# Split of the weight-square sums between the Scalar and Vector engines in the weight-quantisation prologue

A Trainium2 kernel in raw Bass, reviewed for correctness before it was run.

## The reference

~~~python
import numpy as np
import jax
import jax.numpy as jnp
def _softmax(x, axis=-1):
    return jax.nn.softmax(x, axis=axis)
def _gelu(x):
    return jax.nn.gelu(x, approximate=True)
def _silu(x):
    return jax.nn.silu(x)
def _sigmoid(x):
    return jax.nn.sigmoid(x)
def _layernorm(x, axis=-1, eps=1e-05):
    m = jnp.mean(x, axis=axis, keepdims=True)
    v = jnp.var(x, axis=axis, keepdims=True)
    return (x - m) / jnp.sqrt(v + eps)
def _scatter_add(tgt, idx, src, axis=0):
    return tgt.at[idx].add(src)
def _segment_sum(src, seg, n):
    return jax.ops.segment_sum(src, seg, n)
kernel_name = 'mk_metaformer_d1_conv_nchw2048_r4_c02cf1'
def setup_inputs(seed: int=0):
    np.random.seed(seed)
    _w = jnp.asarray
    def _rec_inputs():
        import jax
        import jax.numpy as jnp
        _gk = jax.random.key(seed)
        x = -0.0002221 + 1 * jax.random.normal(jax.random.fold_in(_gk, 1), (16, 512, 24, 8), jnp.float32)
        return x
    x = _rec_inputs()
    def _L0_conv_setup():
        import jax, jax.numpy as jnp
        from jax import lax
        import numpy as np
        B, C, H, W = (16, 512, 24, 8)
        CR = C // 8
        key = jax.random.key(seed)
        k1, k2, k3, k4 = jax.random.split(key, 4)
        x = jax.random.normal(k1, (B, C, H, W), dtype=jnp.float32)
        fc1_w = jax.random.normal(k2, (CR, C), dtype=jnp.float32) * (1.0 / np.sqrt(C))
        fc2_w = jax.random.normal(k3, (C, CR), dtype=jnp.float32) * (1.0 / np.sqrt(CR))
        sa_w = jax.random.normal(k4, (1, 2, 7, 7), dtype=jnp.float32) * 0.1
        return {'x': x, 'fc1_w': fc1_w, 'fc2_w': fc2_w, 'sa_w': sa_w}
    _L0_conv_all = _L0_conv_setup()
    _L0_conv_in = {k: v for k, v in _L0_conv_all.items() if k in ('fc1_w', 'fc2_w', 'sa_w')}
    del _L0_conv_all
    def _L0_ffn_setup():
        import jax, jax.numpy as jnp
        import numpy as np
        EPS = 1e-05
        def _bitlinear(x, w):
            rms = jax.lax.rsqrt(jnp.maximum(jnp.mean(w * w), EPS))
            w_quant = jnp.clip(jnp.round(w * rms), -1.0, 1.0) / rms
            w_quant = jax.lax.stop_gradient(w_quant - w) + w
            scale = 127.0 / jnp.maximum(jnp.max(jnp.abs(x), axis=-1, keepdims=True), EPS)
            x_quant = jnp.clip(jnp.round(x * scale), -128.0, 127.0) / scale
            x_quant = jax.lax.stop_gradient(x_quant - x) + x
            return jnp.einsum('bsd,fd->bsf', x_quant, w_quant)
        key = jax.random.key(seed)
        k1, k2, k3 = jax.random.split(key, 3)
        n_embd, d_ff = (512, 2048)
        B, S = (4, 512)
        x = jax.random.normal(k1, (B, S, n_embd), dtype=jnp.float32)
        w1 = jax.random.normal(k2, (d_ff, n_embd), dtype=jnp.float32) * 0.02
        w2 = jax.random.normal(k3, (n_embd, d_ff), dtype=jnp.float32) * 0.02
        return {'x': x, 'w1': w1, 'w2': w2}
    _L0_ffn_all = _L0_ffn_setup()
    _L0_ffn_in = {k: v for k, v in _L0_ffn_all.items() if k in ('w1', 'w2')}
    del _L0_ffn_all
    return {'x': x, 'L0_conv_fc1_w': _L0_conv_in['fc1_w'], 'L0_conv_fc2_w': _L0_conv_in['fc2_w'], 'L0_conv_sa_w': _L0_conv_in['sa_w'], 'L0_ffn_w1': _L0_ffn_in['w1'], 'L0_ffn_w2': _L0_ffn_in['w2']}
def reference(x, L0_conv_fc1_w, L0_conv_fc2_w, L0_conv_sa_w, L0_ffn_w1, L0_ffn_w2):
    import jax
    import jax.numpy as jnp
    def _L0_conv_ref(x, fc1_w, fc2_w, sa_w):
        import jax, jax.numpy as jnp
        from jax import lax
        import numpy as np
        B, C, H, W = (16, 512, 24, 8)
        CR = C // 8
        avg = jnp.mean(x, axis=(2, 3))
        mx = jnp.max(x, axis=(2, 3))
        def mlp(v):
            return jax.nn.relu(v @ fc1_w.T) @ fc2_w.T
        ca = jax.nn.sigmoid(mlp(avg) + mlp(mx))
        x = x * ca[:, :, None, None]
        avg_s = jnp.mean(x, axis=1, keepdims=True)
        max_s = jnp.max(x, axis=1, keepdims=True)
        s = jnp.concatenate([avg_s, max_s], axis=1)
        s = lax.conv_general_dilated(s, sa_w, window_strides=(1, 1), padding=[(3, 3), (3, 3)], dimension_numbers=('NCHW', 'OIHW', 'NCHW'))
        return x * jax.nn.sigmoid(s)
    def _L0_ffn_ref(x, w1, w2):
        import jax, jax.numpy as jnp
        import numpy as np
        EPS = 1e-05
        def _bitlinear(x, w):
            rms = jax.lax.rsqrt(jnp.maximum(jnp.mean(w * w), EPS))
            w_quant = jnp.clip(jnp.round(w * rms), -1.0, 1.0) / rms
            w_quant = jax.lax.stop_gradient(w_quant - w) + w
            scale = 127.0 / jnp.maximum(jnp.max(jnp.abs(x), axis=-1, keepdims=True), EPS)
            x_quant = jnp.clip(jnp.round(x * scale), -128.0, 127.0) / scale
            x_quant = jax.lax.stop_gradient(x_quant - x) + x
            return jnp.einsum('bsd,fd->bsf', x_quant, w_quant)
        h = _bitlinear(x, w1)
        h = jax.nn.gelu(h, approximate=False)
        out = _bitlinear(h, w2)
        return out
    def _gn(v, G=32, eps=1e-05):
        B_, C_, H_, W_ = v.shape
        g = v.reshape(B_, G, C_ // G, H_, W_)
        m = jnp.mean(g, axis=(2, 3, 4), keepdims=True)
        s = jnp.var(g, axis=(2, 3, 4), keepdims=True)
        return ((g - m) / jnp.sqrt(s + eps)).reshape(v.shape)
    def _ln_c(v, eps=1e-06):
        m = jnp.mean(v, axis=1, keepdims=True)
        s = jnp.var(v, axis=1, keepdims=True)
        return (v - m) / jnp.sqrt(s + eps)
    def _ln_t(v, eps=1e-05):
        m = jnp.mean(v, axis=-1, keepdims=True)
        s = jnp.var(v, axis=-1, keepdims=True)
        return (v - m) / jnp.sqrt(s + eps)
    def _to_tokens(v):
        B_, C_, H_, W_ = v.shape
        return v.reshape(B_, C_, H_ * W_).transpose(0, 2, 1)
    def _from_tokens(t, like):
        B_, C_, H_, W_ = like.shape
        return t.transpose(0, 2, 1).reshape(B_, C_, H_, W_)
    x = x + _L0_conv_ref(_ln_c(x), L0_conv_fc1_w, L0_conv_fc2_w, L0_conv_sa_w)
    t = _to_tokens(x)
    t = t + _L0_ffn_ref(_ln_t(t), L0_ffn_w1, L0_ffn_w2)
    x = _from_tokens(t, x)
    return x
_drawn_inputs = setup_inputs
def setup_inputs(seed=0):
    import zlib
    import numpy as np
    out = dict(_drawn_inputs(seed))
    spreads = {}
    factors = {}
    for name, (base, spread) in spreads.items():
        noise = np.random.default_rng([zlib.crc32(name.encode()), seed]).standard_normal(out[name].shape)
        drawn = base * np.exp(spread * noise) if base else spread * noise
        out[name] = jnp.asarray(drawn.astype(out[name].dtype))
    for name, factor in factors.items():
        out[name] = (out[name] * factor).astype(out[name].dtype)
    return out
~~~

## The kernel before

This version passed the check below.

Parts that the change does not touch are left out, as marked.

~~~python
import concourse.bass as bass
from concourse import mybir
from contextlib import ExitStack
def metaformer_kernel(nc, x, fc1_w, fc2_w, sa_w, w1, w2, out):
    f32, f16, bf16 = mybir.dt.float32, mybir.dt.float16, mybir.dt.bfloat16
    ALU, ACT, AX = mybir.AluOpType, mybir.ActivationFunctionType, mybir.AxisListType
    B, C, H, W = x.shape
    F = w1.shape[0]
    J = fc1_w.shape[0]
    KS = sa_w.shape[2]
    HALO = KS // 2
    P = 128
    IMG = H * W
    TOK = 2 * IMG
    NT = TOK // P
    NC = C // P
    NF = F // P
    FB = F // 512
    NP = B // 2
    ROWS = P // W
    SPLIT = IMG - P
    EPS = 1e-5
    LN_EPS1, LN_EPS2 = 1e-6, 1e-5
    F16_ZERO = 1536.0
    MAGIC = 1.5 * 2 ** 23 + 0x6600
    x_v = x.rearrange("b (k p) h w -> b p k (h w)", p=P)
    out_v = out.rearrange("b (k p) h w -> b p k (h w)", p=P)
    ctx = ExitStack()
    with ctx:
        def sb(name, shape, dt=f32):
            return ctx.enter_context(nc.sbuf_tensor(name, shape, dt))
        def pb(name, shape, dt=f32):
            return ctx.enter_context(nc.psum_tensor(name, shape, dt))
        def sem(name):
            return ctx.enter_context(nc.semaphore(name))
        w1_room = sb("w1_room", [P, NF * C])
        w1_raw = w1_room[:, :].rearrange("p (k c) -> p k c", c=C)
        w2_raw = sb("w2_raw", [P, NC, F])
        w1T = sb("w1T", [P, NC, F], f16)
        w2T = sb("w2T", [P, NF, C], f16)
        fc1_raw = sb("fc1_raw", [J, C])
        fc2_raw = sb("fc2_raw", [P, NC, J])
        fc1T = sb("fc1T", [P, NC, J])
        fc2T = sb("fc2T", [J, C])
        w_sq = sb("w_sq", [P, 2, 4])
        w_sum = sb("w_sum", [P, 2])
        w_ms = sb("w_ms", [P, 2])
        w_rms = sb("w_rms", [P, 2])
        w_unit = sb("w_unit", [P, 2])
        inv_n = sb("inv_n", [P, P])
        half_pow = sb("half_pow", [P, NT])
        id32 = sb("id32", [P, P])
        id16 = sb("id16", [P, P], f16)
        idb = sb("idb", [P, P], bf16)
        TAPS = KS * W
        DIAG0 = P
        diagonal = sb("diagonal", [TAPS, DIAG0 + TAPS + P], bf16)
        taps_rev = sb("taps_rev", [TAPS, 2, W])
        taps = sb("taps", [TAPS, 2, W])
        taps_r1 = sb("taps_r1", [TAPS, 2, W])
        taps_split = sb("taps_split", [TAPS, 3, 2, W], bf16)
        band = sb("band", [P, 3, 2, 3 * ROWS, W], bf16)
        band_mid = sb("band_mid", [P, 3, 2, ROWS, W], bf16)
        img_pick = sb("img_pick", [6, TOK], bf16)
        x_in = [sb(f"x_in{i}", [P, NC, TOK]) for i in range(2)]
        xt = [sb(f"xt{i}", [P, NT, C]) for i in range(2)]
        v1 = sb("v1", [P, NT, C])
        pv = [sb(f"pv{i}", [P, NT, C]) for i in range(2)]
        t = [sb(f"t{i}", [P, NT, C]) for i in range(2)]
        cen = [sb(f"cen{i}", [P, C]) for i in range(2)]
        xq = [sb(f"xq{i}", [P, NT, NC, P], f16) for i in range(2)]
        g = [w1_room[:, i * F:(i + 1) * F] for i in range(2)]
        hq = [sb(f"hq{i}", [P, NF, P], f16) for i in range(2)]
        res = [sb(f"res{i}", [P, C]) for i in range(2)]
        out_sb = [w1_room[:, 2 * F + i * NC * TOK:2 * F + (i + 1) * NC * TOK].rearrange("p (k t) -> p k t", k=NC)
                  for i in range(2)]
        junk = sb("junk", [P, F], bf16)
        junk_v = sb("junk_v", [P, F], bf16)
        junk_p = sb("junk_p", [P, C], bf16)
        junk_m = sb("junk_m", [P, 2, IMG], bf16)
        sharp_bias = sb("sharp_bias", [P, 1])
        st1 = sb("st1", [P, NT, 6])
        mv1 = sb("mv1", [P, NT, 2])
        minus_mean = sb("minus_mean", [P, NT])
        ve1 = sb("ve1", [P, NT])
        rs1 = sb("rs1", [P, NT])
        pooled = sb("pooled", [P, NC, 4])
        stat_r1 = sb("stat_r1", [P, NT, 2])
        stat_split = sb("stat_split", [P, NT, 2, 3], bf16)
        conv_sum = sb("conv_sum", [P, NT])
        hid_r = sb("hid_r", [J, 4])
        hid = sb("hid", [J, 2])
        ca_tanh = sb("ca_tanh", [P, NC, 2])
        ca = sb("ca", [P, NC, 2])
        ca_r1 = sb("ca_r1", [P, NC, 2])
        ca_split = sb("ca_split", [P, NC, 2, 3], bf16)
        caT = sb("caT", [6, C], bf16)
        ch_stat = [sb(f"ch_stat{i}", [P, NT, 2]) for i in range(2)]
        sg_tanh = [sb(f"sg_tanh{i}", [P, NT]) for i in range(2)]
        sg = [sb(f"sg{i}", [P, NT]) for i in range(2)]
        st2 = sb("st2", [P, 6])
        mv2 = [sb(f"mv2_{i}", [P, 2]) for i in range(2)]
        ve2 = sb("ve2", [P, 1])
        rs2 = [sb(f"rs2_{i}", [P, 1]) for i in range(2)]
        amax1 = sb("amax1", [P, 1])
        lim1 = sb("lim1", [P, 1])
        rec1 = sb("rec1", [P, 1])
        q1 = [sb(f"q1_{i}", [P, 1]) for i in range(2)]
        s1 = [sb(f"s1_{i}", [P, NT]) for i in range(2)]
        amax2 = sb("amax2", [P, 2])
        lim2 = sb("lim2", [P, 1])
        lim127 = sb("lim127", [P, 1])
        q2 = [sb(f"q2_{i}", [P, 1]) for i in range(2)]
        s2 = [sb(f"s2_{i}", [P, 1]) for i in range(2)]
        ps_h = [pb(f"ps_h{i}", [P, 512]) for i in range(2)]
        ps_t = [pb(f"ps_t{i}", [P, 1024], f16) for i in range(2)]
        ps_o = pb("ps_o", [P, 512])
        front = [pb(f"front{i}", [P, 512]) for i in range(2)]
        small = pb("small", [P, 512])
        front16 = [b[:, :].bitcast(f16) for b in front]
        h_start = [ps_h[0][:, :], ps_h[1][:, :], ps_h[0][:, :], ps_h[1][:, :]]
        h_loop = [ps_h[0][:, :], ps_h[1][:, :], ps_t[1][:, :].bitcast(f32), ps_h[0][:, :]]
        fc1_ps = small[0:J, 16:20]
        fc2_ps = small[:, 32:32 + 2 * NC].rearrange("p (k i) -> p k i", i=2)
        conv_ps = small[:, 48:48 + 3 * NT].rearrange("p (o j) -> p o j", j=3)
        ms_ps = ps_o[:, 4 * P - 2:4 * P]
        ROW_COLS = 3 * 2 * W
        BAND_ROWS = ROWS + 2 * HALO
        PER_BANK = 512 // ROW_COLS
        band_ps = [(0, PER_BANK, ps_h[0][:, 0:PER_BANK * ROW_COLS]),
                   (PER_BANK, PER_BANK, ps_h[1][:, 0:PER_BANK * ROW_COLS]),
                   (2 * PER_BANK, BAND_ROWS - 2 * PER_BANK,
                    small[:, 256:256 + (BAND_ROWS - 2 * PER_BANK) * ROW_COLS])]
        caT_ps = small[:, 128:128 + C // 2].bitcast(bf16)
        x_loaded = [sem(f"x_loaded{i}") for i in range(2)]
        w1_loaded = [sem(f"w1_loaded{i}") for i in range(4)]
        w2_loaded = [sem(f"w2_loaded{i}") for i in range(4)]
        fc_loaded = sem("fc_loaded")
        taps_loaded = sem("taps_loaded")
        out_stored = [sem(f"out_stored{i}") for i in range(2)]
        consts_ready = sem("consts_ready")
        masks_ready = sem("masks_ready")
        taps_zeroed = sem("taps_zeroed")
        band_zeroed = sem("band_zeroed")
        fc_turned = sem("fc_turned")
        fc_ready = sem("fc_ready")
        taps_turned = sem("taps_turned")
        taps_ready = sem("taps_ready")
        w_clipped = sem("w_clipped")
        band_placed = sem("band_placed")
        band_ready = sem("band_ready")
        squares_done = sem("squares_done")
        w_sum_ready = sem("w_sum_ready")
        ms_ready = sem("ms_ready")
        w_ms_ready = sem("w_ms_ready")
        w_rms_ready = sem("w_rms_ready")
        w_even_rounded = sem("w_even_rounded")
        w_odd_rounded = sem("w_odd_rounded")
        w_turned = sem("w_turned")
        w_copied_s = sem("w_copied_s")
        w_copied_v = sem("w_copied_v")
        w_unit_ready = sem("w_unit_ready")
        vector_step = sem("vector_step")
        pool_step = sem("pool_step")
        waits_passed = sem("waits_passed")
        x_turned = sem("x_turned")
        xt_ready = sem("xt_ready")
        stats1_ready = sem("stats1_ready")
        normed = sem("normed")
        v1_turned = sem("v1_turned")
        max_ready = sem("max_ready")
        mean_ready = sem("mean_ready")
        stat_ready = sem("stat_ready")
        conv_sum_ready = sem("conv_sum_ready")
        fc1_done = sem("fc1_done")
        hid_ready = sem("hid_ready")
        fc2_done = sem("fc2_done")
        ca_tanh_ready = sem("ca_tanh_ready")
        ca_ready = sem("ca_ready")
        ca_turned = sem("ca_turned")
        caT_ready = sem("caT_ready")
        ca_spread = sem("ca_spread")
        scaled = sem("scaled")
        summed = sem("summed")
        conv_done = sem("conv_done")
        sg_tanh_ready = sem("sg_tanh_ready")
        stats2_ready = sem("stats2_ready")
        rs2_ready = sem("rs2_ready")
        q1_ready = sem("q1_ready")
        cen_rounded = sem("cen_rounded")
        xq_turned = sem("xq_turned")
        xq_ready = sem("xq_ready")
        h_done = sem("h_done")
        g_ready = sem("g_ready")
        q2_ready = sem("q2_ready")
        g_rounded = sem("g_rounded")
        h_turned = sem("h_turned")
        hq_ready = sem("hq_ready")
        o_done = sem("o_done")
        res_ready = sem("res_ready")
        res_turned = sem("res_turned")
        out_ready = sem("out_ready")
        block = ctx.enter_context(nc.Block())
        class Pair:
            def __init__(self, j, c):
                self.j, self.c, self.par = j, c, c % 2
            def at(self, k, more=0):
                return self.j * (2 * k) + (k * self.c + more)
            def half(self, k, more=0):
                return self.j * k + (k * (self.c // 2) + more)
            def plus(self, d):
                return Pair(self.j, self.c + d)
        class Tile:
            def __init__(self, pair, s):
                self.pair, self.s = pair.plus(s // NT), s % NT
                self.par = (self.pair.par * NT + self.s) % 2
            def at(self, k=1, more=0):
                return self.pair.at(NT * k, self.s * k + more)
        SQUARES_BY_VECTOR = [(2,), (2, 3)]
        BY_VECTOR = [(1, 3), (1, 5)]
        BY_SCALAR = [[n for n in range(8) if n not in BY_VECTOR[k]] for k in range(2)]
        def copied(k, n):
            for semaphore, banks in ((w_copied_v, BY_VECTOR), (w_copied_s, BY_SCALAR)):
                if n in banks[k]:
                    return semaphore, k * len(banks[0]) + banks[k].index(n) + 1
        def wait(eng, semaphore, value):
            if not isinstance(value, int) or value > 0:
                eng.wait_ge(semaphore, value)
        def weight_block(k, n, m):
            return (m // 2, 2 * n + m % 2) if k == 0 else (n // 2, n % 2 * 8 + m)
        def weight_dst(k, n):
            if k == 0:
                return w1T[:, :, 2 * n * P:(2 * n + 2) * P]
            return w2T[:, n % 2 * 8:(n % 2 + 1) * 8, tile_cols(n // 2)]
        def weight_src(k, n):
            return ps_t[n % 2][:, :].rearrange("p (a b) -> p a b", b=2 * P if k == 0 else P)
        def quarter(k, raw, i):
            return raw[:, 4 * i:4 * i + 4, :] if k == 0 else raw[:, i, :]
        OUT_BANK, V1_BANK, XQ_BANK, X_BANK, CA_BANK = [0, 1, 0], [1, 0, 0, 0], [1, 1, 0], [0, 1, 1], [0, 1, 1]
        TURN = 2 * (NT * (7 + 5 + 1) + 9)
        def wait_all(eng, pairs):
            for semaphore, value in pairs:
                wait(eng, semaphore, value)
        def steady(eng):
            eng.sem_inc(waits_passed, 1)
        def low_halves(ap):
            return ap.bitcast(f16).rearrange("p (c two) -> p c two", two=2)[:, :, 0]
        def tile_cols(s):
            return slice(s * P, (s + 1) * P)
        @block.sync
        def _(sp):
            def load_x(pair, source=None):
                wait(sp, x_turned, pair.at(NT, -NT))
                for i in range(2):
                    src = x_v[pair.at(2, i) if source is None else source * 2 + i]
                    sp.dma_start(x_in[pair.par][:, :, i * IMG:(i + 1) * IMG], src).then_inc(x_loaded[pair.par], 16)
            def store_out(pair):
                for i in range(2):
                    wait(sp, out_ready, pair.at(NT, 2 + i))
                    sp.dma_start(out_v[pair.at(2, i)], out_sb[pair.par][:, :, i * IMG:(i + 1) * IMG]).then_inc(out_stored[pair.par], 16)
            for par in range(2):
                sp.sem_inc(out_stored[par], 32)
            sp.wait_ge(taps_zeroed, 1)
            for wi in range(W):
                first = max(0, wi + HALO - (W - 1))
                last = min(KS - 1, wi + HALO)
                slot = (W - 1) - (wi + HALO - first)
                sp.dma_start(taps_rev[wi:TAPS:W, :, slot:slot + last - first + 1],
                             sa_w[0, :, :, first:last + 1].rearrange("c d k -> d c k")).then_inc(taps_loaded, 16)
            w1_v = w1.rearrange("(k p) c -> p k c", p=P)
            w2_v = w2.rearrange("(k p) f -> p k f", p=P)
            for i in range(4):
                sp.dma_start(w1_raw[:, 4 * i:4 * i + 4, :], w1_v[:, 4 * i:4 * i + 4, :]).then_inc(w1_loaded[i], 16)
            load_x(Pair(0, 1))
            for i in range(4):
                sp.dma_start(w2_raw[:, i, :], w2_v[:, i, :]).then_inc(w2_loaded[i], 16)
            load_x(Pair(0, 2))
            with sp.Fori(0, 2) as j:
                load_x(Pair(j, 3))
                store_out(Pair(j, 0))
                load_x(Pair(j, 4))
                store_out(Pair(j, 1))
            load_x(Pair(0, 7))
            store_out(Pair(0, 4))
            load_x(Pair(0, 8), source=NP - 2)
            store_out(Pair(0, 5))
            store_out(Pair(0, 6))
            store_out(Pair(0, 7))
            for par in range(2):
                sp.wait_ge(out_stored[par], 32 * NP // 2 + 32)
        @block.gpsimd
        def _(pool):
            made = [0]
            def step(ins):
                made[0] += 1
                ins.then_inc(pool_step, 1)
            pool.memset(taps_rev[:, :, :], 0.0).then_inc(taps_zeroed, 1)
            for m in (id32, id16, idb):
                step(pool.memset(m[:, :], 0.0))
            step(pool.memset(diagonal[:, :], 0.0))
            step(pool.memset(img_pick[:, :], 1.0))
            step(pool.memset(half_pow[:, :], -0.5))
            pool.wait_ge(pool_step, made[0])
            for m in (id32, id16, idb):
                pool.affine_select(out=m[:, :], in_=m[:, :], compare_op=ALU.not_equal, fill=1.0, base=0,
                                   pattern=[[-1, P]], channel_multiplier=1).then_inc(consts_ready, 1)
            pool.affine_select(out=diagonal[:, :], in_=diagonal[:, :], compare_op=ALU.not_equal, fill=1.0,
                               base=-DIAG0, pattern=[[1, DIAG0 + TAPS + P]],
                               channel_multiplier=-1).then_inc(consts_ready, 1)
            pool.affine_select(out=img_pick[:, 0:IMG], in_=img_pick[:, 0:IMG], compare_op=ALU.is_ge, fill=0.0,
                               base=2, pattern=[[0, IMG]], channel_multiplier=-1).then_inc(consts_ready, 1)
            pool.affine_select(out=img_pick[:, IMG:TOK], in_=img_pick[:, IMG:TOK], compare_op=ALU.is_ge, fill=0.0,
                               base=-3, pattern=[[0, IMG]], channel_multiplier=1).then_inc(consts_ready, 1)
            pool.memset(band[:, :, :, :, :], 0.0).then_inc(band_zeroed, 1)
            pool.memset(band_mid[:, :, :, :, :], 0.0).then_inc(band_zeroed, 1)
            def weight_rms(k):
                pool.wait_ge(w_ms_ready, k + 1)
                pool.tensor_tensor(w_rms[:, k:k + 1], w_ms[:, k:k + 1], half_pow[:, 0:1], ALU.pow).then_inc(w_rms_ready, 1)
            def round_weights(k, raw):
                pool.wait_ge(w_rms_ready, k + 1)
                for i in (1, 3):
                    part = quarter(k, raw, i)
                    pool.tensor_scalar(part, part, w_rms[:, k:k + 1], MAGIC, ALU.mult, ALU.add).then_inc(w_odd_rounded, 1)
            class Chain:
                def __init__(self, done):
                    self.done, self.j, self.turn = done, 0, 0
                def mark(self, ins):
                    self.done += 1
                    ins.then_inc(pool_step, 1)
                def link(self, ins):
                    self.mark(ins)
                    pool.wait_ge(pool_step, self.j * self.turn + self.done)
            chain = Chain(made[0])
            def rstd(out_ap, tmp, var, eps, n, signal):
                steady(pool)
                chain.link(pool.tensor_scalar(tmp, var, eps, 1.0, ALU.add, ALU.mult))
                pool.tensor_tensor(out_ap, tmp, half_pow[:, 0:n], ALU.pow).then_inc(signal, 1)
            def normalise1(pair, *tiles):
                cols = slice(tiles[0], tiles[-1] + 1)
                wait(pool, stats1_ready, pair.at(NT, tiles[-1] + 1))
                steady(pool)
                chain.link(pool.tensor_scalar(ve1[:, cols], mv1[:, cols, 1], LN_EPS1, 1.0, ALU.add, ALU.mult))
                chain.mark(pool.tensor_tensor(rs1[:, cols], ve1[:, cols], half_pow[:, cols], ALU.pow))
                chain.link(pool.tensor_scalar(minus_mean[:, cols], mv1[:, cols, 0], -1.0, 0.0, ALU.mult, ALU.add))
                wait(pool, v1_turned, pair.at(NC))
                wait(pool, scaled, pair.at(NT))
                steady(pool)
                for s in tiles:
                    pool.tensor_scalar(v1[:, s, :], xt[pair.par][:, s, :], minus_mean[:, s:s + 1], rs1[:, s:s + 1],
                                       ALU.add, ALU.mult).then_inc(normed, 1)
            def rstd2(tile):
                wait(pool, stats2_ready, tile.at(1, 1))
                wait(pool, q1_ready, tile.at(1, -1))
                rstd(rs2[tile.par][:, :], ve2[:, :], mv2[tile.par][:, 1:2], LN_EPS2, 1, rs2_ready)
            def round_x(tile):
                wait(pool, q1_ready, tile.at(1, 1))
                c = cen[tile.par]
                steady(pool)
                pool.tensor_scalar(c[:, :], c[:, :], q1[tile.par][:, 0:1], MAGIC, ALU.mult, ALU.add).then_inc(cen_rounded, 1)
            def round_g(tile):
                wait(pool, q2_ready, tile.at(1, 1))
                c = g[tile.par]
                steady(pool)
                pool.tensor_scalar(c[:, :], c[:, :], q2[tile.par][:, 0:1], MAGIC, ALU.mult, ALU.add).then_inc(g_rounded, 1)
            normalise1(Pair(0, 0), 0, 1, 2)
            weight_rms(0)
            round_weights(0, w1_raw)
            normalise1(Pair(0, 1), 0, 1, 2)
            rstd2(Tile(Pair(0, 0), 0))
            round_x(Tile(Pair(0, 0), 0))
            weight_rms(1)
            round_weights(1, w2_raw)
            rstd2(Tile(Pair(0, 0), 1))
            round_x(Tile(Pair(0, 0), 1))
            round_g(Tile(Pair(0, 0), 0))
            rstd2(Tile(Pair(0, 0), 2))
            round_x(Tile(Pair(0, 0), 2))
            round_g(Tile(Pair(0, 0), 1))
            normalise1(Pair(0, 2), 0, 1, 2)
            def body(pair, attend, normalise):
                for s in range(NT):
                    if normalise:
                        rstd2(Tile(pair.plus(1), s))
                        round_x(Tile(pair.plus(1), s))
                    if attend and s == NT - 1:
                        normalise1(pair.plus(3), 0)
                    if normalise or s < NT - 2:
                        round_g(Tile(pair, s + 2))
                if attend:
                    normalise1(pair.plus(3), 1, 2)
            entry = chain.done
            with pool.Fori(0, 3) as j:
                chain.j, chain.turn = j, 2 * (3 + 3 + NT)
                body(Pair(j, 0), True, True)
                body(Pair(j, 1), True, True)
                assert chain.done - entry == chain.turn
            chain.j, chain.done = 0, entry + 3 * chain.turn
            body(Pair(0, 6), False, True)
            body(Pair(0, 7), False, False)
        @block.scalar
        def _(act):
            for i in range(2):
                act.dma_start(x_in[0][:, :, i * IMG:(i + 1) * IMG], x_v[i]).then_inc(x_loaded[0], 16)
            act.dma_start(fc1_raw[:, :], fc1_w).then_inc(fc_loaded, 16)
            act.dma_start(fc2_raw[:, :, :], fc2_w.rearrange("(k p) j -> p k j", p=P)).then_inc(fc_loaded, 16)
            def copy(out_ap, in_ap, signal, func=ACT.Copy, **more):
                act.activation(out_ap, in_ap, func, **more).then_inc(signal, 1)
            def copy_x(tile, bank):
                wait(act, x_turned, tile.at(1, 1))
                wait(act, q1_ready, tile.at(1, 1 - 2 * NT))
                copy(xt[tile.pair.par][:, tile.s, :], front[bank][:, :], xt_ready)
            def token_mean(pair, k, bank):
                wait(act, max_ready, pair.at(NC, k + 1))
                if k == 0:
                    wait(act, fc1_done, pair.at(1))
                for i in range(2):
                    wait(act, mean_ready, pair.at(2 * NC, 2 * k + i - 1))
                    copy(junk_m[:, i, :], front[bank][:, i * IMG:(i + 1) * IMG], mean_ready, scale=1.0 / IMG,
                         accum_out=pooled[:, k, 2 + i:3 + i])
# ... lines 420 to 463 left out
            def squares(k, raw, loaded, turns):
                for turn in turns:
                    i = [i for i in range(4) if i not in SQUARES_BY_VECTOR[k]][turn]
                    act.wait_ge(loaded[i], 16)
                    wait(act, squares_done, 3 * k + turn)
# ... lines 469 to 568 left out
        def _(dve):
# ... lines 570 to 690 left out
            def squares(k, raw, loaded):
                for i in SQUARES_BY_VECTOR[k]:
                    dve.wait_ge(loaded[i], 16)
                    part = quarter(k, raw, i)
# ... lines 695 to 1119 left out
_INS = ["x", "L0_conv_fc1_w", "L0_conv_fc2_w", "L0_conv_sa_w", "L0_ffn_w1", "L0_ffn_w2"]
def kernel(**inputs):
# ... lines 1122 to 1127 left out
    for name in _INS:
        a = _np.ascontiguousarray(inputs[name])
        arrays[f"in_{name}"] = a
        args.append(nc.dram_tensor(f"in_{name}", a.shape, _mybir.dt.from_np(a.dtype), kind="ExternalInput").ap())
    shape = inputs["x"].shape
    args.append(nc.dram_tensor("out_0", shape, _mybir.dt.float32, kind="ExternalOutput").ap())
# ... lines 1134 to 1137 left out
~~~

## The change

Each FFN weight matrix needs its mean square before it can be quantised to three levels. The four quarters of each matrix are squared and summed partly by VectorE and partly by ScalarE, according to `SQUARES_BY_VECTOR`. For `w2`, VectorE now takes quarters 1 and 2 and ScalarE takes quarters 0 and 3. The quarters arrive in index order, so both engines get early work and the last quarter falls to ScalarE's second turn.

~~~diff
--- before.py
+++ after.py
@@ -215,9 +215,9 @@
                 self.pair, self.s = pair.plus(s // NT), s % NT
                 self.par = (self.pair.par * NT + self.s) % 2
             def at(self, k=1, more=0):
                 return self.pair.at(NT * k, self.s * k + more)
-        SQUARES_BY_VECTOR = [(2,), (2, 3)]
+        SQUARES_BY_VECTOR = [(2,), (1, 2)]
         BY_VECTOR = [(1, 3), (1, 5)]
         BY_SCALAR = [[n for n in range(8) if n not in BY_VECTOR[k]] for k in range(2)]
         def copied(k, n):
             for semaphore, banks in ((w_copied_v, BY_VECTOR), (w_copied_s, BY_SCALAR)):
~~~

## The check

The check is the build for the chip, then a run in the instruction-level simulator with its race detector on. The run must end, and the outputs must be finite and agree with the reference within bounds. The ways it can end:

A. it passes
B. a data race: two accesses to the same memory (SBUF, PSUM or DRAM) that nothing orders, a PSUM bank conflict among them
C. a semaphore race: a wait that different increments can meet, or an increment or clear that is not ordered with a wait and can change what the wait sees
D. deadlock or hang: instructions wait on each other for ever, whether the build finds the cycle, the simulator stops, or the run times out
E. NaN or inf turns up in an output or on the way
F. wrong values: finite, but they differ from the reference by more than the check allows
G. a read of memory that was never written or still holds another tile's data, or an access out of bounds
H. the build refuses the kernel: no space, an operand or instruction that the hardware rules do not allow, or a check of the builder such as low-precision accumulation
I. the chip stops the program with an error

## The review, before the run

The edit changes one table entry. `SQUARES_BY_VECTOR[1]` goes from `(2, 3)` to `(1, 2)`, so ScalarE's derived list for k = 1 goes from [0, 1] to [0, 3]. Several bodies that use it are left out, so the visible lines must carry the argument.

**Coverage.** For k = 1, VectorE iterates `for i in SQUARES_BY_VECTOR[k]` and gets 1 and 2. ScalarE picks `[i for i in range(4) if i not in SQUARES_BY_VECTOR[k]][turn]` and gets 0 and 3. Together they cover all four quarters exactly once. `w_sq` is `[P, 2, 4]`, one column per quarter. The omitted writes most likely index it by `i`. The k = 0 split, VectorE on 2 and ScalarE on 0, 1 and 3, already interleaves the two engines' columns and passed.

**Semaphore counts.** ScalarE waits `wait(act, squares_done, 3 * k + turn)`. Three k = 0 turns precede k = 1, so the waits are 3 and 4 and the total is 5. Both lists keep their lengths of 2 and 2, so every count derived from them is unchanged. The base of 3 matches ScalarE's three k = 0 turns alone, so VectorE does not appear to add to this semaphore.

**Reads after the load.** Each engine waits on the semaphore of the quarter it reads: `act.wait_ge(loaded[i], 16)` and `dve.wait_ge(loaded[i], 16)`. Each `w2_loaded[i]` receives one DMA increment of 16. The index used for the wait also selects the data, so the edit cannot separate them. `quarter(1, raw, i)` is `raw[:, i, :]`, which is exactly what load i fills.

**Deadlock.** ScalarE's second turn now waits for quarter 3 instead of quarter 1. SP issues all four `w2` loads before `load_x(Pair(0, 2))`, which is the first load to wait on `x_turned` (value 3·2 − 3 = 3). `load_x(Pair(0, 1))` waits on 3·1 − 3 = 0, so it has no wait. The only earlier block on SP is `taps_zeroed`, which Pool's first instruction meets. Neither ScalarE nor VectorE can hold back quarter 3. A late arrival stalls ScalarE but closes no cycle.

**In-place rounding after the squares.** Pool overwrites quarters 1 and 3 in `round_weights`, after `pool.wait_ge(w_rms_ready, k + 1)`. That follows `w_ms_ready`, which needs the completed mean square and therefore all four partial sums. The reader of quarter 1 is now VectorE and of quarter 3 ScalarE, the reverse of before. Both readers feed the same sum, so the order is transitive for each. For k = 0 ScalarE reads both 1 and 3 before Pool rounds them, so a ScalarE reader of an odd quarter is already proven there. The even quarters keep their readers: ScalarE on 0 and VectorE on 2.

**Buffer reuse.** `w2_raw` is its own tensor, separate from `w1_room`, which `g` and `out_sb` reuse. The scratch outputs `junk` and `junk_v` depend on the order of turns, not on quarter indices.

**Shapes and operands.** Every `w2` quarter is `[128, 2048]` fp32 starting at partition 0. No instruction's form changes, only its offset. No PSUM bank is involved in the squares themselves.

**Numerics.** Two partial sums change engine. That moves the fp32 mean square by perhaps 1e-7 relative. Among about one million `w2` weights, the expected number that cross a rounding threshold is well below one. A single flipped weight would change one product in a 2048-term sum. The result stays finite and close.

**Least trust.** The omitted VectorE square body and the sum after it deserve the least trust. A hard-coded `w_sq` column, or a wait tied to quarter 3, would break there. Deriving the ScalarE list from the table suggests the split was meant to be edited.

A 94%, B 1.5%, C 1%, D 1%, E 0.3%, F 1%, G 0.8%, H 0.3%, I 0.1%

Forecast: A

## The result

The version passed the check.

## An earlier try

An earlier version of this change read memory that it had not written, or went out of bounds:

~~~text
RuntimeError: Attempt to read data for sbuf tensor w_sq (id: 14) accessed memory that's partially uninitialized
~~~

From that version to this one:

~~~diff
--- before.py
+++ after.py
@@ -210,19 +210,19 @@
                 return self.j * k + (k * (self.c // 2) + more)
             def plus(self, d):
                 return Pair(self.j, self.c + d)
         class Tile:
             def __init__(self, pair, s):
                 self.pair, self.s = pair.plus(s // NT), s % NT
                 self.par = (self.pair.par * NT + self.s) % 2
             def at(self, k=1, more=0):
                 return self.pair.at(NT * k, self.s * k + more)
-        SQUARES_BY_VECTOR = [(2,), (2,)]
+        SQUARES_BY_VECTOR = [(2,), (1, 2)]
         BY_VECTOR = [(1, 3), (1, 5)]
         BY_SCALAR = [[n for n in range(8) if n not in BY_VECTOR[k]] for k in range(2)]
         def copied(k, n):
             for semaphore, banks in ((w_copied_v, BY_VECTOR), (w_copied_s, BY_SCALAR)):
                 if n in banks[k]:
                     return semaphore, k * len(banks[0]) + banks[k].index(n) + 1
         def wait(eng, semaphore, value):
             if not isinstance(value, int) or value > 0:
                 eng.wait_ge(semaphore, value)
~~~

## Why

**Coverage and list lengths.** With `SQUARES_BY_VECTOR = [(2,), (1, 2)]`, VectorE's loop `for i in SQUARES_BY_VECTOR[k]` gives quarters 1 and 2 of `w2`. ScalarE's list `[i for i in range(4) if i not in SQUARES_BY_VECTOR[k]]` is [0, 3]. Before the change the lists were (2, 3) and [0, 1]. Both engines keep two quarters, so anything elsewhere that depends on the counts still fits.

**The earlier try shows that lengths matter, not only coverage.** It had `[(2,), (2,)]`. VectorE then had one `w2` quarter, and ScalarE's list was [0, 1, 3]. On paper the table still covered all four quarters, yet the run stopped on a read of `w_sq` as "partially uninitialized".

The printed signature explains how this can happen. In `squares(k, raw, loaded, turns)` the caller supplies the turns, and `[turn]` only selects from the derived list. If the `w2` callers ask for turns 0 and 1 only, ScalarE squares quarters 0 and 1, VectorE squares 2, and quarter 3 leaves its sum unwritten. With [0, 3] the same two turns reach quarters 0 and 3, and nothing is missing.

The callers are left out. A sum that waits for too small a count and reads before a third turn would fit the message as well. The evidence does not separate the two. In either case a one-quarter shift between engines broke the version, and restoring two and two repaired it.

**Semaphore values.** ScalarE waits `wait(act, squares_done, 3 * k + turn)`. With two `w2` turns the values are 3 and 4, the same as before, because the expression depends on k and the caller's turn, not on the table. No increment was added or removed.

**Loads.** The same `i` selects the semaphore and the data: `act.wait_ge(loaded[i], 16)` on ScalarE, and `dve.wait_ge(loaded[i], 16)` beside `part = quarter(k, raw, i)` on VectorE. SP gives each `w2_loaded[i]` its own DMA, which fills `w2_raw[:, i, :]`, exactly what `quarter(1, raw, i)` returns. A slip that took the wait's index from the turn and the data's index from the list would let ScalarE read quarter 3 after awaiting load 1 instead of load 3 (not run).

**Waiting on quarter 3.** ScalarE's second turn now needs the last `w2` load. Before that load SP issues the taps, `w1`, `load_x(Pair(0, 1))` and `w2` loads 0 to 2. The only wait ahead of it is `sp.wait_ge(taps_zeroed, 1)`, met by Pool's first instruction. `load_x(Pair(0, 1))` computes 3·1 − 3 = 0 and waits for nothing. `load_x(Pair(0, 2))`, which waits for `x_turned` at 3, comes after all four. Apart from that first Pool instruction, which itself waits for nothing, no compute engine can hold quarter 3 back, so this wait closes no cycle.

**Rounding in place.** Pool rewrites quarters 1 and 3 in `round_weights`, after `pool.wait_ge(w_rms_ready, k + 1)`. `weight_rms` signals that semaphore only after waiting for `w_ms_ready`, and the mean square needs every partial sum. The readers of quarters 1 and 3 changed engine, but both still feed that sum. The links from the partial sums to `w_ms_ready` are left out. The race detector reported nothing on this path.

**Numerics.** Two partial sums are now formed by the other engine. The outputs stayed within bounds, but the size of any difference was not measured.

## On a chip

No chip run is shown, so the timing effect of making ScalarE wait for the last `w2` quarter, and any difference between the two engines' square sums on silicon, are open. The load waits should carry over: each quarter has its own semaphore and is awaited at the full 16, which the Trainium skill's "DMA: Bandwidth & Descriptors" gives as the only value that means all data has landed.

## The review in hindsight

The forecast was right. The step that decided it was "Both lists keep their lengths of 2 and 2, so every count derived from them is unchanged". The earlier try shows that this condition mattered: a table with lengths one and three covered the same quarters on paper, and `w_sq` was still read while partly unwritten.

The review also closed the new wait on quarter 3 by working out both `load_x` wait values. It followed the swapped readers of the rounded quarters to the one sum that both feed.

One remark was too generous: "Deriving the ScalarE list from the table suggests the split was meant to be edited." The printed signature `squares(k, raw, loaded, turns)` shows that the number of turns comes from the caller, so the table alone does not fix how many quarters ScalarE squares. A change of lengths would therefore have to be checked against the callers' `turns`. The forecast did not depend on this: the lengths did not change here, and the version before had passed with the same callers.

## What to carry to other kernels

When a table splits work between engines, check that each side's list keeps its length as well as that the lists together cover everything. Look for callers that pass turn numbers or counts beside the table. Here a split that covered every quarter on paper, but moved one item from VectorE to ScalarE, ended in an uninitialised read, while exchanging items at equal lengths passed. Then confirm that each engine awaits the load of the very item it reads, and that any later in-place writer is ordered after both engines.
